# A change to a kernel

A Trainium2 kernel in Tile for eight cores. Each change is traced through the code before it is run; then its result is given, and at the end why.

## The inputs

From the reference program:

~~~python
kernel_name = 'mk_macaron_d1_jaxref_r2_fcdcc5'
_drawn_inputs = setup_float32
def setup_float32(seed: int=0):
    np.random.seed(seed)
    _w = jnp.asarray
    def _L0_attn_setup():
        import jax, jax.numpy as jnp
        import numpy as np
        import math
        B, T, D, H = (2, 1024, 512, 16)
        DH = D // H
        def _rope_tensor(t, dh):
            pos = jnp.arange(t, dtype=jnp.float32)
            angles = pos[:, None] / 10000.0 ** (jnp.arange(0, dh, 2, dtype=jnp.float32) / dh)
            rope = jnp.stack([jnp.cos(angles), jnp.sin(angles)], axis=-1).reshape(t, dh)
            return rope
        def _rotate(x):
            return jnp.stack([-x[..., 1::2], x[..., 0::2]], axis=-1).reshape(x.shape)
        key = jax.random.key(0)
        k1, k2, k3 = jax.random.split(key, 3)
        x = jax.random.normal(k1, (B, T, D), dtype=jnp.float32)
        Wqkv = jax.random.normal(k2, (3 * D, D), dtype=jnp.float32) * 0.02
        bqkv = jnp.zeros((3 * D,), dtype=jnp.float32)
        Wproj = jax.random.normal(k3, (D, D), dtype=jnp.float32) * 0.02
        bproj = jnp.zeros((D,), dtype=jnp.float32)
        return {'x': x, 'Wqkv': Wqkv, 'bqkv': bqkv, 'Wproj': Wproj, 'bproj': bproj}
    _L0_attn_in = _L0_attn_setup()
    def _L0_ffn_setup():
        import jax, jax.numpy as jnp
        import numpy as np
        D_MODEL = 512
        M = 64
        INNER = 16
        key = jax.random.key(0)
        ks = jax.random.split(key, 9)
        def init(k, shape, fan_in):
            bound = 1.0 / np.sqrt(fan_in)
            return jax.random.uniform(k, shape, jnp.float32, -bound, bound)
        x = jax.random.normal(ks[0], (16, 2048, D_MODEL), dtype=jnp.float32)
        Win = init(ks[1], (D_MODEL, M), D_MODEL)
        bin_ = init(ks[2], (M,), D_MODEL)
        W1 = init(ks[3], (M, INNER), 1)
        b1 = init(ks[4], (M, INNER), 1)
        W2 = init(ks[5], (M, INNER), INNER)
        b2 = init(ks[6], (M,), INNER)
        Wout = init(ks[7], (M, D_MODEL), M)
        bout = init(ks[8], (D_MODEL,), M)
        return {'x': x, 'Win': Win, 'bin_': bin_, 'W1': W1, 'b1': b1, 'W2': W2, 'b2': b2, 'Wout': Wout, 'bout': bout}
    _L0_ffn_in = _L0_ffn_setup()
    _d = {'L0_attn_x': _L0_attn_in['x'], 'L0_attn_Wqkv': _L0_attn_in['Wqkv'], 'L0_attn_bqkv': _L0_attn_in['bqkv'], 'L0_attn_Wproj': _L0_attn_in['Wproj'], 'L0_attn_bproj': _L0_attn_in['bproj'], 'L0_ffn_Win': _L0_ffn_in['Win'], 'L0_ffn_bin_': _L0_ffn_in['bin_'], 'L0_ffn_W1': _L0_ffn_in['W1'], 'L0_ffn_b1': _L0_ffn_in['b1'], 'L0_ffn_W2': _L0_ffn_in['W2'], 'L0_ffn_b2': _L0_ffn_in['b2'], 'L0_ffn_Wout': _L0_ffn_in['Wout'], 'L0_ffn_bout': _L0_ffn_in['bout']}
    _x0 = _d['L0_attn_x']
    _d['L0_attn_x'] = jax.random.normal(jax.random.fold_in(jax.random.key(0), 1), (4, 2048, 512), dtype=_x0.dtype)
    del _x0
    return _d
def setup_float32(seed=0):
    import zlib
    import numpy as np
    out = dict(_drawn_inputs(seed))
    spreads = {'L0_attn_bqkv': (0.0, 0.1), 'L0_attn_bproj': (0.0, 0.1)}
    factors = {'L0_ffn_bin_': 8.0}
    for name, (base, spread) in spreads.items():
        noise = np.random.default_rng([zlib.crc32(name.encode()), seed]).standard_normal(out[name].shape)
        drawn = base * np.exp(spread * noise) if base else spread * noise
        out[name] = jnp.asarray(drawn.astype(out[name].dtype))
    for name, factor in factors.items():
        out[name] = (out[name] * factor).astype(out[name].dtype)
    return out
def setup_inputs():
    return {k: jnp.asarray(v).astype(jnp.bfloat16) for k, v in setup_float32(0).items()}
~~~

## The kernel

This version passes the check below. Lines that stand in the diff are not repeated here, as marked.

~~~python
import ml_dtypes
import numpy as np
from concourse import mybir
from concourse.libnrt import (
    TRN2_NUM_CORES_PER_NODE,
    PhysicalAddress,
    get_dma_mask_from_physical,
    logical_to_physical_core_id,
)
F32 = mybir.dt.float32
BF16 = mybir.dt.bfloat16
ACT = mybir.ActivationFunctionType
OP = mybir.AluOpType
POOL = mybir.EngineType.Pool
D = 512
H = 16
DH = 32
NG = 4
NQ = 4
CW = 256
# ... lines 21 to 27 stand in the diff
    d = np.arange(DH)
    c = np.arange(LT)
    rope = np.zeros((2, 128, 2, LT), np.float32)
    mask = np.zeros((2, 128, 2, 64), np.float32)
    i = np.arange(64)
    for r in range(2):
        t = 128 * (c // 64) + 64 * r + c % 64
        ang = t[None, :] / 10000.0 ** ((d - d % 2)[:, None] / DH)
        tab = np.where((d % 2)[:, None] == 0, np.cos(ang), np.sin(ang))
        rope[r, :, 0] = np.tile(tab, (4, 1))
# ... lines 38 to 45 stand in the diff
        rot[k, k + 1] = 1.0
    ones = np.zeros((128, 128), np.float32)
    ones[0] = 1.0
    const = np.stack([np.eye(128, dtype=np.float32), rot, ones], 1)
    return (x.astype(ml_dtypes.bfloat16) for x in (rope, mask, const))
def kernel(tc, ins, outs):
    nc = tc.nc
    ins = {k: v[tuple(slice(None) for _ in v.shape)] for k, v in ins.items()}
    x_in = ins["L0_attn_x"]
    out = outs[0][:, :, :]
    rope_np, mask_np, const_np = _tables()
    rope_d = nc.inline_tensor(rope_np, name="rope_tab")
    mask_d = nc.inline_tensor(mask_np, name="mask_tab")
    const_d = nc.inline_tensor(const_np, name="const_tab")
    nc.scalar.preload_act_table_set("natural_log_exp_and_others")
    from contextlib import ExitStack
    with ExitStack() as es:
        cp = es.enter_context(tc.sbuf_pool(name="cp", bufs=1))
# ... lines 64 to 72 stand in the diff
        recv = [
            nc.dram_tensor(f"recv{q}", [4, 512, D], BF16)[:, :, :] for q in range(NQ)
        ]
        shared = [t[:] for t in (*krecv, *vE, *vO)] + recv
        cc = es.enter_context(
            tc.collective(
                replica_groups=[list(range(8))], shared_outs=shared, sems=2 * NQ
            )
# ... lines 81 to 157 stand in the diff
            pattern=[[-1, 64], [0, 16]],
            compare_op=OP.is_equal,
            fill=0.0,
# ... lines 161 to 170 stand in the diff
        nc.gpsimd.affine_select(
            gw[:, :, 0:64],
            w2c[:].unsqueeze(2).broadcast_to([128, 8, 64]),
            pattern=[[128, 8], [-16, 64]],
            compare_op=OP.is_ge,
            fill=0.0,
            base=0,
            channel_multiplier=1,
        )
        nc.gpsimd.affine_select(
            gw[:, :, 0:64],
            gw[:, :, 0:64],
            pattern=[[-128, 8], [16, 64]],
            compare_op=OP.is_ge,
            fill=0.0,
            base=15,
            channel_multiplier=-1,
# ... lines 188 to 199 stand in the diff
                nc.scalar.copy(dst, src)
            else:
                nc.vector.tensor_copy(dst, src)
        pb = bank()
        for k in range(2):
            nc.tensor.matmul(
                pb[:, k : k + 1], lhsT=brow[:, 1536 + 128 * k : 1664 + 128 * k],
                rhs=onesrow[0:1, 0:1], start=True, stop=True, skip_group_check=True,
            )
        bias_f = cp.tile([128, 2], F32, name="bias_f")
        nc.vector.tensor_copy(bias_f[:], pb[:, 0:2])
        bias_s, bias_g = bias_f[:, 0:1], bias_f[:, 1:2]
        bqk = cp.tile([128, 2, NG], F32, name="bqk")
# ... lines 213 to 219 stand in the diff
                    pb[:, k : k + 1], lhsT=brow[:, 128 * k : 128 * k + 128],
# ... lines 221 to 232 stand in the diff
                    for e in range(3):
                        nc.tensor.transpose(
                            p[:, 128 * e : 128 * e + 128],
                            wq_sb[:, 3 * g + e, 128 * kd : 128 * kd + 128],
                            ident,
                        )
                    evac(
                        wt[:, :, kd, 128 * g : 128 * g + 128].rearrange(
                            "p c (h d) -> p h c d", h=4
# ... lines 242 to 247 stand in the diff
                for k in range(4):
                    nc.tensor.transpose(
                        p[:, 128 * k : 128 * k + 128],
                        wpr_sb[:, k, 128 * kd : 128 * kd + 128],
                        ident,
                    )
                evac(wpt[:, kd, :], p[:, 0:512])
                yield
        def layernorm_t(src, xT):
            st = wp.tile([128, 2, 6], F32, name="st")
            mv = wp.tile([128, 2, 2], F32, name="mv")
            rs = wp.tile([128, 2], F32, name="rs")
# ... lines 260 to 266 stand in the diff
            for j in range(2):
                nc.vector.tensor_scalar(
                    xh[:, j], src[:, j], mv[:, j, 0:1], rs[:, j : j + 1],
                    op0=OP.subtract, op1=OP.mult,
                )
            yield
            for j in range(2):
                p = bank(BF16)
                for kd in range(4):
                    nc.tensor.transpose(
                        p[:, 128 * kd : 128 * kd + 128],
                        xh[:, j, 128 * kd : 128 * kd + 128],
                        ident,
                    )
                evac(
                    xT[:, :, 128 * j : 128 * j + 128],
                    p[:, 0:512].rearrange("p (k c) -> p k c", k=4),
                )
                yield
        def ffn(xT, res, dst):
            p = bank()
            for kd in range(4):
                nc.tensor.matmul(
                    p[:, 0:CW], lhsT=win[:, kd, :], rhs=xT[:, kd, :],
                    start=kd == 0, stop=kd == 3,
                )
            sT = wp.tile([128, CW], BF16, name="sT")
# ... lines 294 to 310 stand in the diff
                yield
            p = bank()
            for k in range(8):
                nc.tensor.matmul(
# ... lines 315 to 333 stand in the diff
        vown = [cp.tile([128, 2, H, VW], BF16, name=f"vown{q}") for q in range(NQ)]
        kall = [cp.tile([128, NG, 4, 128], BF16, name=f"kall{q}") for q in range(NQ)]
        for q in range(NQ):
# ... lines 337 to 402 stand in the diff
            kdst = krecv[q][:].rearrange("p g c -> p (g c)")
            vsrc = vown[q][:].rearrange("p j h e -> p (j h e)")
            for arm in tc.SwitchCoreId([POOL], n=NODE):
                peer = int(arm) ^ 1
                pa = PhysicalAddress.from_phys(peer)
                m = get_dma_mask_from_physical(int(arm), peer)
                for dst, src in (
                    (kdst, ksrc),
                    (vE[q][64:128].rearrange("p j e -> p (j e)"), vsrc[0:64]),
                    (vO[q][0:64].rearrange("p j e -> p (j e)"), vsrc[64:128]),
                ):
                    cc.remote_dma(
                        dst, src, remote_sem=cc.sems[q], pid=pa.pnc, routing_id=pa.rid,
                        dma_engine_mask=m,
                    )
            nc.sync.dma_start(
                out=vE[q][0:64].rearrange("p j e -> p (j e)"), in_=vsrc[0:64]
            )
            nc.sync.dma_start(
                out=vO[q][64:128].rearrange("p j e -> p (j e)"), in_=vsrc[64:128]
            )
        def kcopy(q, own):
            for a in range(2):
                dst = kall[q][:].rearrange("p g (j a) s -> p g j a s", a=2)[:, :, :, a]
                src = kT[q] if own else krecv[q]
                src = src[:].rearrange("p g (j a i) -> p g j a i", j=2, a=2)[:, :, :, a]
                lo = 64 * (a if own else 1 - a)
                nc.vector.tensor_copy(dst[:, :, :, lo : lo + 64], src)
        def arrive(q):
            cc.wait_inc(
                cc.sems[q], 48, acquire=[krecv[q][:], vE[q][:], vO[q][:]]
            )
            kcopy(q, False)
        SC = DH ** -0.5
        pidx = [0]
        def units(q):
            res = []
            for i in range(2 * q):
                res.append([(2 * i, 0, 256, 0), (2 * i + 1, 0, 256, 256)])
            m = 4 * q
            res.append([(m + 1, 64, 192, 0), (m, 0, 256, 192)])
            res.append([(m + 3, 192, 64, 0), (m + 2, 128, 128, 64)])
            return res
        ysb = {}
        rden = {}
        def vblock(m, h):
            t = vE if m % 2 == 0 else vO
            return t[m // 4][:, (m % 4) // 2, VW * h : VW * h + VW]
        def scores(q, g, u):
# ... lines 452 to 458 stand in the diff
                        tiles[h // 2][:, h % 2, off : off + w],
                        lhsT=kall[m // 4][32 * h : 32 * h + 32, g, m % 4, :],
                        rhs=qT[q][32 * h : 32 * h + 32, g, c0 : c0 + w],
                        start=True, stop=True,
                    )
            for pr in range(2):
                nc.scalar.activation(
# ... lines 466 to 485 stand in the diff
            for vi, v in enumerate(us):
                for si, (m, c0, w, off) in enumerate(v):
                    for tt in range(2):
                        if c0 < 128 * tt + 128:
                            n_last[tt] = (vi, si)
            for si, (m, c0, w, off) in enumerate(u):
                for tt in range(2):
                    lo = 128 * tt - c0
                    if lo + 128 <= 0:
                        continue
                    for h in range(4):
                        if lo >= 0:
                            st = pt[:, h, 64 + off + lo : 64 + off + lo + 128]
                        else:
                            st = pt[:, h, 0:128]
                        nc.tensor.matmul(
                            acc[:, tt, h, :], lhsT=st, rhs=vblock(m, 4 * g + h),
                            start=tt not in first, stop=n_last[tt] == (ui, si),
                            skip_group_check=True,
                        )
                    first.add(tt)
            if ui == len(us) - 1:
                rd = rden[q][:, g]
                nc.vector.reciprocal(rd, acc[:, :, :, 32:33])
                nc.vector.tensor_tensor(
                    ysb[q][:].rearrange("p t (h d) -> p t h d", h=H)[
                        :, :, 4 * g : 4 * g + 4, :
                    ],
                    acc[:, :, :, 0:32], rd.broadcast_to([128, 2, 4, 32]), op=OP.mult,
                )
        def post(q):
            y = ysb[q]
            yT = wp.tile([128, 4, CW], BF16, name="yT")
            for j in range(2):
                p = bank(BF16)
                for kd in range(4):
                    nc.tensor.transpose(
                        p[:, 128 * kd : 128 * kd + 128],
                        y[:, j, 128 * kd : 128 * kd + 128], ident,
                    )
                nc.vector.tensor_copy(
                    yT[:, :, 128 * j : 128 * j + 128],
                    p[:, 0:512].rearrange("p (k c) -> p k c", k=4),
# ... lines 529 to 548 stand in the diff
            yield from ffn(xT, x2, o)
            gather(q, o)
        ov = out.rearrange("b (q j a w i) d -> b w q a i j d", q=NQ, j=2, a=2, w=2, i=64)
        def gather(q, o):
            sem = cc.sems[NQ + q]
            for arm in tc.SwitchCoreId([POOL], n=4 * NODE):
                me = int(arm) % NODE
                first = arm.logical - arm.logical % 8
                rank = arm.logical % 8
                peer = logical_to_physical_core_id(first, arm.node_id_4, trn_type="TRN2") % NODE
                if rank:
                    pa = PhysicalAddress.from_phys(peer)
                    dst = recv[q][rank // 2].rearrange(
                        "(j a w i) d -> w a i j d", j=2, a=2, w=2
                    )[rank % 2]
                    for a in range(2):
                        cc.remote_dma(
                            dst[a], o[64 * a : 64 * a + 64], remote_sem=sem, pid=pa.pnc,
                            routing_id=pa.rid, dma_engine_mask=masks8(me, peer),
                        )
                else:
                    cc.wait_inc(sem, 7 * 16, acquire=[recv[q]])
            with tc.If(pid == 0):
                part = recv[q][0].rearrange("(j a w i) d -> w a i j d", j=2, a=2, w=2)[1]
                for a in range(2):
                    pa_ = slice(64 * a, 64 * a + 64)
                    nc.sync.dma_start(out=ov[0, 0, q, a], in_=o[pa_])
                nc.sync.dma_start(
                    out=out[1:4, 512 * q : 512 * q + 512, :], in_=recv[q][1:4]
                )
                for a in range(2):
                    nc.sync.dma_start(out=ov[0, 1, q, a], in_=part[a])
        def masks8(a, b):
            m, n = get_dma_mask_from_physical(a, b), 0
            for e in range(16):
                if m >> e & 1:
                    n += 1
                    if n > 8:
                        m &= ~(1 << e)
            return m
        for q in range(NQ):
            ysb[q] = cp.tile([128, 2, D], BF16, name=f"ysb{q}")
            rden[q] = cp.tile([128, NG, 2, 4, 1], F32, name=f"rden{q}")
        x1T = {}
        def prework_a(q):
            xT = wp.tile([128, 4, CW], BF16, name="xT")
            yield from layernorm_t(xt[q], xT)
            yield from ffn(xT, xt[q], x1[q])
            x1T[q] = wp.tile([128, 4, CW], BF16, name="x1T")
            yield from layernorm_t(x1[q], x1T[q])
        def prework_k(q):
            yield from qk(q, x1T[q], 1, kT[q])
            yield from vproj(q, x1T[q])
            kcopy(q, True)
            send(q)
        def prework_q(q):
            yield from qk(q, x1T[q], 0, qT[q])
            arrive(q)
        def drain(gen):
            for _ in gen:
                pass
        def prework(q):
# ... lines 611 to 627 stand in the diff
            nc.gpsimd.memset(t[:, :, 0:64], 0.0)
        steps = []
        for q in range(NQ):
            us = units(q)
            for g in range(NG):
                for ui in range(len(us)):
                    steps.append((q, g, ui, us))
        jobs = {
            0: [prework(2)],
            1: [],
            2: [prework(3), post(0)],
            3: [post(1), post(2)],
        }
        need = {2: [], 3: []}
        queue = []
        def slot():
            while queue:
                try:
                    next(queue[0])
# ... lines 647 to 672 stand in the diff
    return bass.ds(start, size)
~~~

## The check

Each version is built for the chip and then run in the instruction-level simulator with its race detector on. The run must end, and the outputs must be finite and agree with the reference within bounds. A version can fail by a data race, a semaphore race, a deadlock, NaN or inf, wrong values, a read of memory that it has not written, or a refusal by the build. The simulator fills memory that was never written with NaN and refuses most reads of bytes that still belong to an earlier tile. Tile gives a tile its slot at its first write; tiles of one tag take their slots in the order in which the code first writes them, while other ready work may be reordered; a deadlock over slots is found when the kernel is built.

## Change 1, to the kernel above

~~~diff
--- before.py
+++ after.py
@@ -21,7 +21,7 @@
 LT = 1024
 VW = 33
 S_BUFS = 3
-W_BUFS = 1
+W_BUFS = 2
 def input_shard_spec():
     return {"L0_attn_x": (("core_a", "core_b"), None, None)}
 def _tables():
@@ -38,8 +38,8 @@
         rope[r, :, 1] = np.tile(1.0 - tab, (4, 1))
         own = (i[:, None] <= i[None, :]).astype(np.float32)
         other = np.full((64, 64), float(r))
-        mask[r, 0:64, 0], mask[r, 64:128, 0] = own, other
-        mask[r, 0:64, 1], mask[r, 64:128, 1] = other, own
+        mask[r, 0:64, 0], mask[r, 64:128, 0] = other, own
+        mask[r, 0:64, 1], mask[r, 64:128, 1] = own, other
     rot = np.zeros((128, 128), np.float32)
     for k in range(0, 128, 2):
         rot[k + 1, k] = -1.0
@@ -64,9 +64,7 @@
         wp = es.enter_context(tc.sbuf_pool(name="wp", bufs=2))
         early_stack = ExitStack()
         ep = early_stack.enter_context(tc.sbuf_pool(name="ep", bufs=1))
-        ps_s = es.enter_context(tc.psum_pool(name="ps_s", bufs=S_BUFS))
-        ps_a = es.enter_context(tc.psum_pool(name="ps_a", bufs=1))
-        ps_w = es.enter_context(tc.psum_pool(name="ps_w", bufs=W_BUFS))
+        ps_e = early_stack.enter_context(tc.psum_pool(name="ps_e", bufs=8))
         krecv = [cp.tile([128, NG, CW], BF16, name=f"krecv{q}") for q in range(NQ)]
         vE = [cp.tile([128, 2, H * VW], BF16, name=f"vE{q}") for q in range(NQ)]
         vO = [cp.tile([128, 2, H * VW], BF16, name=f"vO{q}") for q in range(NQ)]
@@ -81,77 +79,82 @@
         )
         pid = nc.sync.partition_id()
         r = pid % 2
+        ENG = mybir.EngineType
+        es.enter_context(
+            tc.manual_schedule(
+                engines={ENG.PE, ENG.Activation, ENG.DVE, ENG.Pool, ENG.SP}
+            )
+        )
         const = cp.tile([128, 3, 128], BF16, name="const")
         ident, rotp, onesrow = const[:, 0, :], const[:, 1, :], const[:, 2, :]
-        xv = x_in[0].rearrange("(q j a w i) d -> w a i q j d", q=NQ, j=2, a=2, w=2, i=64)
+        xv = x_in[0].rearrange("(n a w i) d -> w a i n d", n=2 * NQ, a=2, w=2, i=64)
         xall = cp.tile([128, NQ, 2, D], BF16, name="xall")
         xt = [xall[:, q] for q in range(NQ)]
-        for qs in (slice(0, 1), slice(1, NQ)):
+        win = cp.tile([128, 4, 128], BF16, name="win")
+        w1 = cp.tile([64, 16], BF16, name="w1")
+        w2r = cp.tile([8, 128], BF16, name="w2r")
+        brow = ep.tile([1, 1792], BF16, name="brow")
+        exw = cp.tile([128, 8 * 128], BF16, name="exw")
+        gw = cp.tile([128, 8, 128], BF16, name="gw")
+        wout = cp.tile([128, D], BF16, name="wout")
+        bprow = cp.tile([128, D], BF16, name="bprow")
+        wq_sb = ep.tile([128, 12, D], BF16, name="wq_sb")
+        wpr_sb = ep.tile([128, 4, D], BF16, name="wpr_sb")
+        rope = cp.tile([128, 2, LT], BF16, name="rope")
+        mask = cp.tile([128, 2, 64], BF16, name="mask")
+        eps = cp.tile([128, 1], F32, name="eps")
+        def load_x(lo, hi):
             for a in range(2):
-                for q in range(NQ)[qs]:
-                    nc.sync.dma_start(
-                        out=xall[64 * a : 64 * a + 64, q],
-                        in_=xv[bass_ds(r, 1), a, :, q].rearrange("w i j d -> (w i) j d"),
-                    )
-            if qs.start == 0:
-                nc.scalar.dma_start(out=const[:], in_=const_d[:, :, :])
-                win = cp.tile([128, 4, 128], BF16, name="win")
-                nc.gpsimd.memset(win[:, :, 64:128], 0.0)
-                nc.scalar.dma_start(
-                    out=win[:, :, 0:64],
-                    in_=ins["L0_ffn_Win"].rearrange("(k p) m -> p k m", p=128),
-                )
-                w1 = cp.tile([64, 16], BF16, name="w1")
-                nc.scalar.dma_start(out=w1[:], in_=ins["L0_ffn_W1"])
-                w2r = cp.tile([8, 128], BF16, name="w2r")
-                nc.scalar.dma_start(
-                    out=w2r[:],
-                    in_=ins["L0_ffn_W2"].flatten().rearrange("(k p) -> k p", p=128),
-                )
-                brow = ep.tile([1, 1792], BF16, name="brow")
-                nc.vector.memset(brow[:, 1536:1792], 0.0)
-                nc.vector.memset(brow[:, 1600:1601], 1.0)
-                nc.vector.memset(brow[:, 1728:1729], 1.0)
-                nc.sync.dma_start(out=brow[:, 1536:1600], in_=ins["L0_ffn_bin_"].unsqueeze(0))
-                nc.sync.dma_start(out=brow[:, 1664:1728], in_=ins["L0_ffn_b2"].unsqueeze(0))
-                exw = cp.tile([128, 8 * 128], BF16, name="exw")
-                nc.gpsimd.memset(exw[:], 0.0)
-                gw = cp.tile([128, 8, 128], BF16, name="gw")
-                nc.gpsimd.memset(gw[:], 0.0)
-                wout = cp.tile([128, D], BF16, name="wout")
-                nc.gpsimd.memset(wout[:], 0.0)
-                nc.sync.dma_start(out=wout[0:64, :], in_=ins["L0_ffn_Wout"])
                 nc.sync.dma_start(
-                    out=wout[64:65, :], in_=ins["L0_ffn_bout"].unsqueeze(0)
-                )
-                wq_sb = ep.tile([128, 12, D], BF16, name="wq_sb")
-                wqv = ins["L0_attn_Wqkv"].rearrange("(k p) d -> p k d", p=128)
-                for k in range(0, 12, 6):
-                    nc.scalar.dma_start(out=wq_sb[:, k : k + 6], in_=wqv[:, k : k + 6])
-                nc.scalar.dma_start(
-                    out=brow[:, 0:1536].rearrange("o (c n d) -> o c n d", c=3, d=DH),
-                    in_=ins["L0_attn_bqkv"]
-                    .rearrange("(n c d) -> c n d", c=3, d=DH)
-                    .unsqueeze(0),
-                )
-        rope = cp.tile([128, 2, LT], BF16, name="rope")
+                    out=xall[64 * a : 64 * a + 64].rearrange("p q j d -> p (q j) d")[
+                        :, 2 * lo : 2 * hi
+                    ],
+                    in_=xv[bass_ds(r, 1), a, :, 2 * lo : 2 * hi].rearrange(
+                        "w i n d -> (w i) n d"
+                    ),
+                )
+        nc.vector.memset(brow[:, 1536:1792], 0.0)
+        nc.vector.memset(brow[:, 1600:1601], 1.0)
+        nc.vector.memset(brow[:, 1728:1729], 1.0)
+        nc.vector.memset(wout[:], 0.0)
+        nc.vector.memset(exw[:], 0.0)
+        nc.vector.memset(gw[:], 0.0)
+        nc.vector.memset(win[:, :, 64:128], 0.0)
+        nc.vector.memset(eps[:], 1e-5)
+        nc.vector.memset(bprow[:], 0.0)
+        nc.scalar.dma_start(out=const[:], in_=const_d[:, :, :])
+        nc.scalar.dma_start(
+            out=win[:, :, 0:64],
+            in_=ins["L0_ffn_Win"].rearrange("(k p) m -> p k m", p=128),
+        )
+        load_x(0, 1)
+        nc.gpsimd.dma_start(out=w1[:], in_=ins["L0_ffn_W1"])
+        nc.gpsimd.dma_start(
+            out=w2r[:], in_=ins["L0_ffn_W2"].flatten().rearrange("(k p) -> k p", p=128)
+        )
+        nc.gpsimd.dma_start(out=brow[:, 1536:1600], in_=ins["L0_ffn_bin_"].unsqueeze(0))
+        nc.gpsimd.dma_start(out=brow[:, 1664:1728], in_=ins["L0_ffn_b2"].unsqueeze(0))
+        nc.gpsimd.dma_start(out=wout[0:64, :], in_=ins["L0_ffn_Wout"])
+        nc.gpsimd.dma_start(out=wout[64:65, :], in_=ins["L0_ffn_bout"].unsqueeze(0))
+        wqv = ins["L0_attn_Wqkv"].rearrange("(k p) d -> p k d", p=128)
+        nc.sync.dma_start(out=wq_sb[:, 0:6], in_=wqv[:, 0:6])
+        load_x(1, 2)
+        nc.sync.dma_start(out=wq_sb[:, 6:12], in_=wqv[:, 6:12])
         nc.sync.dma_start(
             out=rope[:], in_=rope_d[bass_ds(r, 1)].rearrange("w p k c -> (w p) k c")
         )
-        mask = cp.tile([128, 2, 64], BF16, name="mask")
+        nc.sync.dma_start(
+            out=brow[:, 0:1536].rearrange("o (c n d) -> o c n d", c=3, d=DH),
+            in_=ins["L0_attn_bqkv"].rearrange("(n c d) -> c n d", c=3, d=DH).unsqueeze(0),
+        )
+        load_x(2, NQ)
         nc.sync.dma_start(
             out=mask[:], in_=mask_d[bass_ds(r, 1)].rearrange("w p k c -> (w p) k c")
         )
-        wpr_sb = ep.tile([128, 4, D], BF16, name="wpr_sb")
-        nc.scalar.dma_start(
+        nc.sync.dma_start(
             out=wpr_sb[:], in_=ins["L0_attn_Wproj"].rearrange("(k p) d -> p k d", p=128)
         )
-        bprow = cp.tile([128, D], BF16, name="bprow")
-        nc.gpsimd.memset(bprow[:], 0.0)
-        nc.scalar.dma_start(out=bprow[0:1, :], in_=ins["L0_attn_bproj"].unsqueeze(0))
-        eps = cp.tile([128, 1], F32, name="eps")
-        nc.vector.memset(eps[:], 1e-5)
-        nc.vector.tensor_scalar(wout[:], wout[:], 0.5, None, op0=OP.mult)
+        nc.sync.dma_start(out=bprow[0:1, :], in_=ins["L0_attn_bproj"].unsqueeze(0))
         nc.gpsimd.affine_select(
             exw[0:64, :].rearrange("p (m i) -> p m i", i=16),
             w1[:].unsqueeze(1).broadcast_to([64, 64, 16]),
@@ -161,10 +164,10 @@
             base=0,
             channel_multiplier=1,
         )
-        nc.sync.dma_start(
+        nc.gpsimd.dma_start(
             out=exw[64:65, :], in_=ins["L0_ffn_b1"].flatten().unsqueeze(0)
         )
-        w2p = ps_w.tile([128, 8], BF16, name="wk")
+        w2p = ps_e.tile([128, 8], BF16, name="wk")
         nc.tensor.transpose(w2p[:], w2r[:], ident[0:8, 0:8])
         w2c = cp.tile([128, 8], BF16, name="w2c")
         nc.vector.tensor_copy(w2c[:], w2p[:])
@@ -188,12 +191,15 @@
         )
         early = [True]
         flip = [0]
+        late = {}
+        def width():
+            return 512 if early[0] else 256
         def bank(dt=F32):
-            n = 512 if dt == F32 else 1024
             if early[0]:
-                t = ps_s.tile([128, 2 * n], dt, name="sc")
-                return t[:, 0:n]
-            return ps_w.tile([128, n], dt, name="wk")[:]
+                n = 512 if dt == F32 else 1024
+                return ps_e.tile([128, n], dt, name="wk")[:]
+            n = 256 if dt == F32 else 512
+            return late["w"].tile([128, n], dt, name="wk")[:]
         def evac(dst, src):
             flip[0] += 1
             if early[0] and flip[0] % 2:
@@ -213,7 +219,7 @@
         bv = cp.tile([128, H, DH], BF16, name="bv")
         wt = cp.tile([128, 3, 4, D], BF16, name="wt")
         wpt = cp.tile([128, 4, D], BF16, name="wpt")
-        def transpose_weights():
+        def biases():
             pb = bank()
             for k in range(8):
                 nc.tensor.matmul(
@@ -221,12 +227,15 @@
                     rhs=onesrow[0:1, 0:1], start=True, stop=True, skip_group_check=True,
                 )
             nc.vector.tensor_copy(bqk[:].rearrange("p c g -> p (c g)"), pb[:, 0:8])
+            yield
             pb = bank()
             nc.tensor.matmul(
                 pb[:, 0:512], lhsT=onesrow[0:1, :], rhs=brow[:, 1024:1536],
                 start=True, stop=True,
             )
-            nc.vector.tensor_copy(bv[:].rearrange("p h d -> p (h d)"), pb[:, 0:512])
+            nc.scalar.copy(bv[:].rearrange("p h d -> p (h d)"), pb[:, 0:512])
+            yield
+        def transpose_weights():
             for g in range(NG):
                 for kd in range(4):
                     p = bank(BF16)
@@ -242,6 +251,7 @@
                         ),
                         p[:, 0:384].rearrange("p (h c d) -> p h c d", h=4, c=3),
                     )
+                    yield
         def transpose_wproj():
             for kd in range(4):
                 p = bank(BF16)
@@ -260,7 +270,7 @@
             for j in range(2):
                 nc.vector.bn_stats(st[:, j], src[:, j])
                 nc.vector.bn_aggr(mv[:, j], st[:, j])
-            yield
+                yield
             nc.scalar.activation(rs[:], mv[:, :, 1], ACT.Ln, bias=eps[:])
             nc.scalar.activation(rs[:], rs[:], ACT.Exp, scale=-0.5)
             xh = wp.tile([128, 2, D], BF16, name="xh")
@@ -294,17 +304,18 @@
             nc.vector.tensor_scalar(sT[:], p[:, 0:CW], bias_s, None, op0=OP.add)
             yield
             hT = wp.tile([128, 8, CW], BF16, name="hT")
-            for k in range(4):
+            n = width() // CW
+            for k in range(0, 8, n):
                 p = bank()
-                for e in range(2):
+                for e in range(n):
                     nc.tensor.matmul(
                         p[:, CW * e : CW * e + CW],
-                        lhsT=exw[:, 128 * (2 * k + e) : 128 * (2 * k + e) + 128],
+                        lhsT=exw[:, 128 * (k + e) : 128 * (k + e) + 128],
                         rhs=sT[:], start=True, stop=True,
                     )
-                dsth = hT[:, 2 * k : 2 * k + 2, :]
-                srch = p[:, 0:512].rearrange("p (e c) -> p e c", e=2)
-                if early[0] and k % 2:
+                dsth = hT[:, k : k + n, :]
+                srch = p[:, 0 : n * CW].rearrange("p (e c) -> p e c", e=n)
+                if early[0] and k % 4:
                     nc.scalar.activation(dsth, srch, ACT.Relu)
                 else:
                     nc.vector.tensor_scalar(dsth, srch, 0.0, None, op0=OP.max)
@@ -315,19 +326,23 @@
                     p[:, 0:CW], lhsT=gw[:, k, :], rhs=hT[:, k, :],
                     start=k == 0, stop=k == 7,
                 )
-                if k == 3:
+                if k == 3 and not early[0]:
                     yield
             gT = wp.tile([128, CW], BF16, name="gT")
             nc.vector.tensor_scalar(gT[:], p[:, 0:CW], bias_g, None, op0=OP.add)
             yield
+            n = width()
             for j in range(2):
-                p = bank()
-                nc.tensor.matmul(
-                    p[:, 0:D], lhsT=gT[:, 128 * j : 128 * j + 128], rhs=wout[:],
-                    start=True, stop=True,
-                )
-                nc.vector.tensor_tensor(dst[:, j], p[:, 0:D], res[:, j], op=OP.add)
-                yield
+                for c in range(0, D, n):
+                    p = bank()
+                    nc.tensor.matmul(
+                        p[:, 0:n], lhsT=gT[:, 128 * j : 128 * j + 128],
+                        rhs=wout[:, c : c + n], start=True, stop=True,
+                    )
+                    nc.vector.tensor_tensor(
+                        dst[:, j, c : c + n], p[:, 0:n], res[:, j, c : c + n], op=OP.add
+                    )
+                    yield
         x1 = [cp.tile([128, 2, D], F32, name=f"x1_{q}") for q in range(NQ)]
         qT = [cp.tile([128, NG, CW], BF16, name=f"qT{q}") for q in range(NQ)]
         kT = [cp.tile([128, NG, CW], BF16, name=f"kT{q}") for q in range(NQ)]
@@ -337,66 +352,65 @@
             nc.gpsimd.memset(vown[q][:, :, :, 32:33], 1.0)
         def qk(q, xT, c, dstT):
             cs = slice(CW * q, CW * q + CW)
-            for gp in range(2):
+            n = width() // CW
+            for g0 in range(0, NG, n):
+                raw = wp.tile([128, 2, CW], BF16, name="raw")
                 p = bank()
-                raw = wp.tile([128, 2, CW], BF16, name="raw")
-                for e in range(2):
-                    g = 2 * gp + e
+                for e in range(n):
+                    g = g0 + e
+                    pe = p[:, CW * e : CW * e + CW]
                     for kd in range(4):
                         nc.tensor.matmul(
-                            p[:, CW * e : CW * e + CW],
-                            lhsT=wt[:, c, kd, 128 * g : 128 * g + 128],
-                            rhs=xT[:, kd, :],
-                            start=kd == 0, stop=kd == 3,
+                            pe, lhsT=wt[:, c, kd, 128 * g : 128 * g + 128],
+                            rhs=xT[:, kd, :], start=kd == 0, stop=kd == 3,
                         )
                     if early[0]:
                         nc.scalar.activation(
-                            raw[:, e], p[:, CW * e : CW * e + CW], ACT.Identity,
-                            bias=bqk[:, c, g : g + 1],
+                            raw[:, e], pe, ACT.Identity, bias=bqk[:, c, g : g + 1]
                         )
                     else:
                         nc.vector.tensor_scalar(
-                            raw[:, e], p[:, CW * e : CW * e + CW],
-                            bqk[:, c, g : g + 1], None, op0=OP.add,
+                            raw[:, e], pe, bqk[:, c, g : g + 1], None, op0=OP.add
                         )
-                    yield
+                yield
                 t1 = wp.tile([128, 2, CW], BF16, name="t1")
                 nc.gpsimd.tensor_tensor(
-                    t1[:], raw[:],
-                    rope[:, 0, cs].unsqueeze(1).broadcast_to([128, 2, CW]),
+                    t1[:, 0:n], raw[:, 0:n],
+                    rope[:, 0, cs].unsqueeze(1).broadcast_to([128, n, CW]),
                     op=OP.mult,
                 )
                 pr = bank()
                 nc.tensor.matmul(
-                    pr[:, 0:512], lhsT=rotp,
-                    rhs=raw[:].rearrange("p e c -> p (e c)"), start=True, stop=True,
+                    pr[:, 0 : n * CW], lhsT=rotp,
+                    rhs=raw[:, 0:n].rearrange("p e c -> p (e c)"), start=True, stop=True,
                 )
                 t2 = wp.tile([128, 2, CW], BF16, name="t2")
                 nc.vector.tensor_tensor(
-                    t2[:], pr[:, 0:512].rearrange("p (e c) -> p e c", e=2),
-                    rope[:, 1, cs].unsqueeze(1).broadcast_to([128, 2, CW]),
+                    t2[:, 0:n], pr[:, 0 : n * CW].rearrange("p (e c) -> p e c", e=n),
+                    rope[:, 1, cs].unsqueeze(1).broadcast_to([128, n, CW]),
                     op=OP.mult,
                 )
                 yield
                 nc.vector.tensor_tensor(
-                    dstT[:, 2 * gp : 2 * gp + 2, :], t1[:], t2[:], op=OP.add
+                    dstT[:, g0 : g0 + n, :], t1[:, 0:n], t2[:, 0:n], op=OP.add
                 )
         def vproj(q, xT):
+            n = width()
             for j in range(2):
-                p = bank()
-                for kd in range(4):
-                    nc.tensor.matmul(
-                        p[:, 0:D], lhsT=xT[:, kd, 128 * j : 128 * j + 128],
-                        rhs=wt[:, 2, kd, :], start=kd == 0, stop=kd == 3,
-                    )
-                    if kd == 1:
-                        yield
-                nc.vector.tensor_tensor(
-                    vown[q][:, j, :, 0:32],
-                    p[:, 0:D].rearrange("p (h d) -> p h d", h=H),
-                    bv[:], op=OP.add,
-                )
-                yield
+                for c in range(0, D, n):
+                    p = bank()
+                    for kd in range(4):
+                        nc.tensor.matmul(
+                            p[:, 0:n], lhsT=xT[:, kd, 128 * j : 128 * j + 128],
+                            rhs=wt[:, 2, kd, c : c + n], start=kd == 0, stop=kd == 3,
+                        )
+                    h0, h1 = c // DH, (c + n) // DH
+                    nc.vector.tensor_tensor(
+                        vown[q][:, j, h0:h1, 0:32],
+                        p[:, 0:n].rearrange("p (h d) -> p h d", d=DH),
+                        bv[:, h0:h1], op=OP.add,
+                    )
+                    yield
         NODE = TRN2_NUM_CORES_PER_NODE
         def send(q):
             ksrc = kT[q][:].rearrange("p g c -> p (g c)")
@@ -452,7 +466,7 @@
             width = sum(s[2] for s in u)
             pt = ptile[pidx[0] % NP]
             pidx[0] += 1
-            tiles = [ps_s.tile([128, 2, 512], F32, name="sc") for _ in range(2)]
+            tiles = [late["s"].tile([128, 2, 512], F32, name="sc") for _ in range(2)]
             for m, c0, w, off in u:
                 for h in range(4):
                     nc.tensor.matmul(
@@ -466,20 +480,20 @@
                     pt[:, 2 * pr : 2 * pr + 2, 64 : 64 + width],
                     tiles[pr][:, :, 0:width], ACT.Exp, scale=SC,
                 )
-            for m, c0, w, off in u:
-                if m >= 4 * q:
-                    dia = pt[:, :, 64 + off : 128 + off]
-                    nc.gpsimd.tensor_tensor(
-                        dia, dia,
-                        mask[:, m % 2, :].unsqueeze(1).broadcast_to([128, 4, 64]),
-                        op=OP.mult,
-                    )
+            if u[0][0] >= 4 * q:
+                b = u[1][3]
+                dia = pt[:, :, 64 : 64 + 2 * b].rearrange("p h (b c) -> p h b c", b=2)
+                dia = dia[:, :, :, 0:64]
+                nc.gpsimd.tensor_tensor(
+                    dia, dia, mask[:].unsqueeze(1).broadcast_to([128, 4, 2, 64]),
+                    op=OP.mult,
+                )
             return pt
         accs = {}
         def values(q, g, ui, us, pt):
             u = us[ui]
             if ui == 0:
-                accs[0] = ps_a.tile([128, 2, 4, VW], F32, name="acc")
+                accs[0] = late["a"].tile([128, 2, 4, VW], F32, name="acc")
                 accs[1] = set()
             acc, first = accs[0], accs[1]
             n_last = {}
@@ -529,20 +543,23 @@
                 )
                 yield
             x2 = wp.tile([128, 2, D], F32, name="x2")
+            n = width()
             for j in range(2):
-                p = bank()
-                for kd in range(4):
+                for c in range(0, D, n):
+                    p = bank()
+                    for kd in range(4):
+                        nc.tensor.matmul(
+                            p[:, 0:n], lhsT=yT[:, kd, 128 * j : 128 * j + 128],
+                            rhs=wpt[:, kd, c : c + n], start=kd == 0, stop=False,
+                        )
                     nc.tensor.matmul(
-                        p[:, 0:D], lhsT=yT[:, kd, 128 * j : 128 * j + 128],
-                        rhs=wpt[:, kd, :], start=kd == 0, stop=False,
-                    )
-                    if kd == 1:
-                        yield
-                nc.tensor.matmul(
-                    p[:, 0:D], lhsT=onesrow, rhs=bprow[:], start=False, stop=True
-                )
-                nc.vector.tensor_tensor(x2[:, j], p[:, 0:D], x1[q][:, j], op=OP.add)
-                yield
+                        p[:, 0:n], lhsT=onesrow, rhs=bprow[:, c : c + n],
+                        start=False, stop=True,
+                    )
+                    nc.vector.tensor_tensor(
+                        x2[:, j, c : c + n], p[:, 0:n], x1[q][:, j, c : c + n], op=OP.add
+                    )
+                    yield
             xT = wp.tile([128, 4, CW], BF16, name="xT")
             yield from layernorm_t(x2, xT)
             o = wp.tile([128, 2, D], BF16, name="o")
@@ -611,17 +628,35 @@
             yield from prework_a(q)
             yield from prework_k(q)
             yield from prework_q(q)
-        drain(prework_a(0))
-        transpose_weights()
-        drain(prework_k(0))
-        drain(prework_a(1))
-        drain(prework_k(1))
-        drain(prework_q(0))
-        drain(transpose_wproj())
+        def chain(*gens):
+            for gen in gens:
+                yield from gen
+        def together(*gens):
+            gens = list(gens)
+            while gens:
+                for gen in list(gens):
+                    try:
+                        next(gen)
+                    except StopIteration:
+                        gens.remove(gen)
+        c1 = prework_a(1)
+        wts = transpose_weights()
+        c0 = prework_a(0)
+        for k, _ in enumerate(c0):
+            next(wts, None)
+            if k >= 6:
+                next(c1, None)
+        drain(wts)
+        drain(biases())
+        together(prework_k(0), c1)
+        together(prework_k(1), prework_q(0), transpose_wproj())
         drain(prework_q(1))
         early[0] = False
         early_stack.close()
         lp = es.enter_context(tc.sbuf_pool(name="lp", bufs=1))
+        late["s"] = es.enter_context(tc.psum_pool(name="ps_s", bufs=S_BUFS))
+        late["a"] = es.enter_context(tc.psum_pool(name="ps_a", bufs=1))
+        late["w"] = es.enter_context(tc.psum_pool(name="ps_w", bufs=W_BUFS))
         NP = 5
         ptile = [lp.tile([128, 4, 576], BF16, name=f"pt{k}") for k in range(NP)]
         for t in ptile:
@@ -647,26 +682,23 @@
                     return
                 except StopIteration:
                     queue.pop(0)
-        ENG = mybir.EngineType
-        order = {ENG.PE, ENG.Activation, ENG.DVE, ENG.Pool}
         LAG = 2
-        with tc.manual_schedule(engines=order):
-            pts = []
-            for n, (q, g, ui, us) in enumerate(steps):
-                if g == 0 and ui == 0:
-                    while queue and q >= 2:
-                        slot()
-                if g == 0 and ui == min(3, len(us) - 1):
-                    queue.extend(jobs[q])
-                pts.append(scores(q, g, us[ui]))
-                slot()
-                if n >= LAG:
-                    values(*steps[n - LAG], pts[n - LAG])
-                slot()
-            for n in range(len(steps) - LAG, len(steps)):
-                values(*steps[n], pts[n])
-            while queue:
-                slot()
+        pts = []
+        for n, (q, g, ui, us) in enumerate(steps):
+            if g == 0 and ui == 0:
+                while queue and q >= 2:
+                    slot()
+            if g == 0 and ui == min(3, len(us) - 1):
+                queue.extend(jobs[q])
+            pts.append(scores(q, g, us[ui]))
+            slot()
+            if n >= LAG:
+                values(*steps[n - LAG], pts[n - LAG])
+            slot()
+        for n in range(len(steps) - LAG, len(steps)):
+            values(*steps[n], pts[n])
+        while queue:
+            slot()
         drain(post(NQ - 1))
 def bass_ds(start, size):
     import concourse.bass as bass
~~~

### Trace

1. The diff, in order.
- `W_BUFS` goes from 1 to 2.
- The mask halves `own`/`other` swap places in slots 0 and 1.
- `ps_e` (8 bufs, tag `wk`) lives in `early_stack`; the pools `ps_s`, `ps_a`, `ps_w` open later.
- `tc.manual_schedule` now covers PE, Activation, DVE, Pool and SP for the whole body.
- The load section is rewritten: `load_x`, DVE memsets, and DMAs moved between queues. The line `nc.vector.tensor_scalar(wout[:], wout[:], 0.5, None, op0=OP.mult)` is among those removed.
- `bank()` returns 256 fp32 columns late and 512 early.
- `biases` is split out with yields. `ffn`, `qk`, `vproj` and `post` step by `width()`.
- The diagonal mask becomes one Pool multiply.
- Prework generators are interleaved with `together`.

2. Mask swap. Does each diagonal block meet the right half? The first diagonal unit is `[(m + 1, 64, 192, 0), (m, 0, 256, 192)]`, so `b = u[1][3]` is 192. `pt[:, :, 64:448]` splits into two runs of 192, and `0:64` picks columns 64-127 and 256-319, which are offsets 0 and 192. The second unit has b = 64 and picks offsets 0 and 64. In both units the odd block stands first. It used `mask[:, 1]`, which was (other, own), and new slot 0 is (other, own). The even block takes slot 1, now (own, other). These agree. For q = 0 the unit with `u[0][0]` = 1 is at least 0, and for non-diagonal units at q = 3 the largest `u[0][0]` is 10, below 12. The operand is SBUF on Pool, which is legal.

3. `load_x`. Old index: `(q j a w i)`. New index: `(n a w i)` with n = 2q + j. Row t = 256n + 128a + 64w + i in both. Calls (0,1), (1,2), (2,4) cover n = 0..7, for a = 0 and 1. All of `xall` is written.

4. Buffers written before their first read. `brow[:, 1536:1792]` is zeroed, the ones go to columns 1600 and 1728, and `bin_` and `b2` fill 1536-1599 and 1664-1727. `brow[:, 0:1536]` arrives on SP before `biases()` is traced. `exw` is zeroed, then selected into rows 0-63, and row 64 is loaded. `gw`, `win[:, :, 64:128]`, `bprow` and `eps` each have a memset. `rope`, `mask` and `wpr_sb` load before use. No unwritten byte appears here.

5. `wout` follows separately. Its writers are now `nc.vector.memset(wout[:], 0.0)`, the DMA into `wout[0:64, :]` and the DMA into `wout[64:65, :]`. Its only reader is the last matmul of `ffn`. Before, a multiply by 0.5 stood between the DMAs and that reader. Does the factor reappear somewhere? In `ffn`, `sT` adds `bias_s`, the hidden layer is a relu, `gT` adds `bias_g`, and the result is `dst[:, j, c : c + n] = p + res`, with `op=OP.add` and no scale. `exw` and `gw` come from `w1` and `w2c` through selects, which apply no scale. `const` still holds identity, rotation and ones. Every elided range of the old code is printed in a hunk, and none holds another factor of 0.5 for the FFN output. The factor is gone from both the weights and the `bout` row, so x + 0.5·ffn(x) has become x + ffn(x).

6. Size of that effect. `ffn` runs in `prework_a` for `x1` and in `post` for `o`. `Wout` lies within ±1/8 over 64 inputs, and the hidden biases reach ±1. With 16 hidden terms weighted within ±1/4, the 64 inner values are some tenths; times a weight of about 0.07, summed over 64, this gives an FFN output of order 0.2. The additional half is about 0.1, applied twice, against values near 1. bf16 rounding of such values is a few thousandths. The shift is finite and systematic on every row.

7. Interleaving and slots. `wp` has two slots per tag. `prework_a(0)` yields 5 in the norm, 8 in `ffn` and 5 in the second norm, which is 18. `wts` yields 16, so it is finished by then. `c1` starts at k = 6. When `c0` starts its second norm at k = 13, `c1` has made 7 advances and left its first norm, so a third `st`, `mv` or `xh` takes a slot whose readers are already issued. In the `together` of `prework_k(1)` and `prework_q(0)`, each generator holds one `raw`, and its next `raw` follows its own `dstT` add. `x1T[0]` and `x1T[1]` are the two `x1T` tiles, both consumed before `prework(2)`. No slot cycle follows.

8. Semaphores. Does the new order strand a core? `send(0)` precedes `arrive(0)`, and `send(1)` is in the same group as `arrive(0)`; `arrive(1)` follows in `prework_q(1)`. Each core issues its sends for a given q before waiting on it, with three DMAs of 16 making 48. The counts and semaphores are unchanged.

9. Early PSUM. `ps_e` is 8 × 2 KiB = 16 KiB, exactly the eight banks that the Trainium skill's PSUM page gives. `early_stack.close()` comes before the late pools open, and every early user has been drained by then.

10. Late PSUM. `sc` is 2 × 512 × 4 = 4096 B, times 3 is 12288 B, or six banks. `acc` is 2·4·33·4 = 1056 B, one bank. `wk` is 256 × 4 or 512 × 2 = 1024 B, times two is 2048 B. If the pair fills one bank, the total is eight. If each slot is rounded to a bank, it is nine and the build has no space. Tiles are described as padded to one bank, which leans toward nine, yet the half-width tiles are sized precisely to share one. No printed line shows the rounding, so this remains a real risk and not a finding. Shared banks would also put PE writes beside DVE reads in one bank, the collision which that page warns about; the printed lines do not show its ordering.

11. Width-256 paths. `vproj` with c = 256 uses heads 8-15 and writes `vown[q][:, j, 8:16]`. `post` closes each 256-column group with the bias matmul. In `qk` with n = 1, `raw[:, 0:1]`, `t1` and `t2` match a 256-column `pr`. `ffn` with n = 1 makes eight hidden passes. All columns are covered.

12. Weighing. The certain fault on every schedule is the lost 0.5 of step 5: finite outputs, wrong on every row, through both FFN halves. The competing possibility is a build refusal over the ninth bank, which would be met earlier but hangs on rounding that is not printed. The forecast is a run that ends with values outside the bounds.

Verdict before the run: it gives wrong values (chance of passing: 4 in 100).

### Result

The version was refused by the build.

~~~text
ValueError: Not enough space for pool "ps_w" with 4 kb per partition, max_allocated=0 in MemoryType.PSUM. There was 1 banks left
Pool allocated at kernel.py:733
~~~

## Trying a fix

Pool `ps_w` asked for 4 kb per partition with 1 banks left. `ps_s` holds three `sc` tiles of 2 × 512 fp32, six banks; `ps_a` holds one; eight minus seven leaves one 2 KiB bank. A late `wk` tile has only 1 KiB, but each slot is padded to a bank, so `W_BUFS = 2` needs two: step 10's open risk. That line is the fault. A repair must keep the total within eight banks; one slot does, and keeps three score slots and the half-width steps, whereas `S_BUFS = 2` would cut score buffering. Step 5's lost factor 0.5 on `wout` is a separate fault which the refusal hid; it must return before the first `ffn`.

~~~diff
--- before.py
+++ after.py
@@ -22,5 +22,5 @@
 VW = 33
 S_BUFS = 3
-W_BUFS = 2
+W_BUFS = 1
 def input_shard_spec():
     return {"L0_attn_x": (("core_a", "core_b"), None, None)}
@@ -156,4 +156,5 @@
         )
         nc.sync.dma_start(out=bprow[0:1, :], in_=ins["L0_attn_bproj"].unsqueeze(0))
+        nc.vector.tensor_scalar(wout[:], wout[:], 0.5, None, op0=OP.mult)
         nc.gpsimd.affine_select(
             exw[0:64, :].rearrange("p (m i) -> p m i", i=16),
~~~

The late pools now take 6 + 1 + 1 = 8 banks. Every late `wk` tile has its readers traced before the next one is written, and `slot` advances only `queue[0]`, so one slot closes no cycle. The multiply follows both `wout` DMAs and the memset, all issued ahead of it, so DVE can wait there safely. A fault in the newly manual order of the early part, which the refusal may have hidden, is the remaining risk; a pass is likelier. Chance of passing: 80 in 100.

The patched version passed the check.

The run confirms that eight banks fit and that one late `wk` slot closes no cycle; the version was not run on a chip. The patch cures the refusal and gives up the second late work buffer, so late tiles of 256 columns take turns in one slot. `S_BUFS = 2` was another place to mend. The restored multiply passed along with it, but no run shows that the check fails without it.

## Why change 1 failed

The rule that decides is the pool's: each PSUM slot is rounded up to whole banks, so a tile narrower than a bank still takes a full one. It comes from the language's pool rules, and the Trainium skill's PSUM page gives the eight banks of 2 KiB. Before the change, `W_BUFS = 1` kept the three pools at exactly eight.

The factor is a second rule: every scale that the add `dst = p + res` does not apply must already be in `p`; here the weights carried it. The original multiply on `wout` did that for `Wout` and the `bout` row alike.

On a chip. The build refuses this version, so no program exists and nothing reaches a chip.

The trace in hindsight. Step 10 did the right sum and then dropped it: "No printed line shows the rounding, so this remains a real risk and not a finding." The padding is a stated rule of the pools, so nine banks followed from the printed shapes. The half-width tile was read as evidence that two slots share a bank. Step 12 then ranked a fault of the run above a refusal that precedes any run.

The lost 0.5 of step 5 is a real difference, and the patched version has the multiply back. Its effect on the outputs was not run alone, and the size in step 6 is an estimate.

To carry over. When a change alters `bufs` or tile sizes in a PSUM pool, round every slot up to a whole number of 2 KiB banks before adding up the pools that are open together; half-bank slots save nothing.
